# A change to a kernel

A Trainium2 kernel in raw Bass. Each change is traced through the code before it is run; then its result is given, and at the end why.

## The inputs

From the reference program:

~~~python
kernel_name = 'mk_cond_resid_d4_seqx_r4_5d671f'
~~~

The reference program's inputs, by name, type and shape:

~~~text
x: float32 [128, 64, 1024]
cond_128: float32 [128, 128]
fside_S_0: float32 [64]
L0_cond_weight: float32 [64, 16, 9]
L0_cond_c_weight: float32 [64, 128]
L1_cond_W0: float32 [128, 128]
L1_cond_b0: float32 [128]
L1_cond_W1: float32 [128, 128]
L1_cond_b1: float32 [128]
L1_cond_W2: float32 [128, 8]
L1_cond_b2: float32 [8]
L1_cond_weight: float32 [8, 64, 64, 1]
L1_cond_bias_k: float32 [8, 64]
L2_cond_W0: float32 [128, 128]
L2_cond_b0: float32 [128]
L2_cond_W1: float32 [128, 128]
L2_cond_b1: float32 [128]
L2_cond_W2: float32 [128, 8]
L2_cond_b2: float32 [8]
L2_cond_weight: float32 [8, 64, 64, 1]
L2_cond_bias_k: float32 [8, 64]
L3_cond_W0: float32 [128, 128]
L3_cond_b0: float32 [128]
L3_cond_W1: float32 [128, 128]
L3_cond_b1: float32 [128]
L3_cond_W2: float32 [128, 8]
L3_cond_b2: float32 [8]
L3_cond_weight: float32 [8, 64, 64, 1]
L3_cond_bias_k: float32 [8, 64]
~~~

## The kernel

This version passes the check below. Parts that the changes do not touch are left out, as marked.

~~~python
from contextlib import ExitStack
import numpy as np
import concourse.bass as bass
from concourse import mybir
F32 = mybir.dt.float32
F32R = mybir.dt.float32r
ALU = mybir.AluOpType
ACT = mybir.ActivationFunctionType
AX_X = mybir.AxisListType.X
B, C, L = 128, 64, 1024
G, CG = 4, 16
TAPS, PAD = 9, 4
PH = 8
J = L // PH
QP = PH // 2
JX = J + 1
S = 4
NQ = B // S
PR = S // 2
D = 128
K = 8
KR = K + 1
PARTS = 4
NL = 3
N = S * J
NH = C // 2
NG = 4
TG = NH // NG
NTAB = NL * TG
BIAS_TURNS = (5, 13)
BIAS_PRODUCTS = (7, 15)
CONV_AFTER = {3: (1, 0), 6: (1, 1), 9: (1, 2), 12: (1, 3), 16: (2, 0), 20: (2, 1)}
CH = 12
CW = NL * NH * 2 * C // CH
NET = dict(cond=B, w0=NL * D, b01=2 * NL, cw=C, fcol=1, w1=NL * D, w2=NL * K)
KEPT = dict(ident=128, parity=2)
ROW = dict(frow=C, b2=NL * K)
TOEP = dict(toep=2 * G * 128, eye_tap=2 * 128)
def columns(tile, widths):
    out, at = {}, 0
    for name, n in widths.items():
        out[name] = tile[:, at:at + n]
        at += n
    return out
def cond_resid_kernel(nc, x_h, net_h, kept_h, row_h, toep_h, mixrow_h, mats_h, out_h):
    with ExitStack() as ctx:
        def sb(name, shape, dt=F32):
            return ctx.enter_context(nc.sbuf_tensor(name, shape, dt))
        def sem(name):
            return ctx.enter_context(nc.semaphore(name))
        bank = [ctx.enter_context(nc.psum_tensor(f"bank{i}", [128, 512], F32)) for i in range(8)]
        conv_ps, mix_ps = bank[0:4], bank[4:6]
        pair_ps, comp_ps = bank[6], bank[7]
        table = [sb(f"table{n}", [128, B // 2, C]) for n in range(NL)]
        early = columns(table[2][:].rearrange("p b c -> p (b c)"), dict(net=sum(NET.values()), mixrow=NL * K * C))
        net = early["net"]
        mixrow = early["mixrow"][0:C + 1].rearrange("p (n m) -> p n m", n=NL)
        kept = sb("kept", [128, sum(KEPT.values())])
        row = sb("row", [1, sum(ROW.values())])
        part = columns(net, NET)
        cond, cw = part["cond"], part["cw"]
        ident, parity = columns(kept, KEPT).values()
        w0, w1, w2 = (part[n].rearrange("p (n m) -> p n m", n=NL) for n in ("w0", "w1", "w2"))
        b01 = part["b01"].rearrange("p (t n) -> p t n", t=2)
        fcol = part["fcol"][0:C, :]
        frow, b2 = columns(row, ROW).values()
        toep_hi = sb("toep_hi", [128, 2, G, 128], F32R)
        toep_lo = sb("toep_lo", [128, 2, G, 128], F32R)
        mixtab = sb("mixtab", [128, NL, NH, 2 * C], F32R)
        ones = sb("ones", [1, B])
        top = sb("top", [B, NL])
        expo = sb("expo", [B, NL, K])
        total = sb("total", [B, NL])
        recip = sb("recip", [B, NL])
        att = sb("att", [B, NL, K])
        att_pad = sb("att_pad", [B, NL, 128], F32R)
        att_parts = att_pad[:, :, 0:PARTS * KR].rearrange("b n (t k) -> b n t k", t=PARTS)
        att_t = sb("att_t", [128, NL, B], F32R)
        vrow = sb("vrow", [B, C])
        vcol = sb("vcol", [C + 1, B])
        vdup = sb("vdup", [B, G, 2, CG])
        beta = sb("beta", [128, B])
        x_sb = sb("x_sb", [128, 2, G, S, JX])
        x_hi = sb("x_hi", [128, 2, G, S, JX], F32R)
        x_lo = sb("x_lo", [128, 2, G, S, JX], F32R)
        conv_sb = sb("conv_sb", [128, 2, G, N])
        out_sb = sb("out_sb", [128, 2, S, QP * J])
        y_sb, y_hi, y_lo = (mixtab[:, n].rearrange("p (r h s) j -> p r h s j", r=2, h=QP) for n in range(NL))
        y_sb = y_sb.bitcast(F32)
        mats = x_sb[:, 1].rearrange("p g s j -> p (g s j)")[0:KR * CH, 0:CW]
        mats_hi = conv_sb[:, 1].rearrange("p g n -> p (g n)")[0:KR * CH, 0:CW].bitcast(F32R)
        mats_lo = out_sb[:, 0].rearrange("p s n -> p (s n)")[0:KR * CH, 0:CW].bitcast(F32R)
        second = columns(out_sb[:, 1].rearrange("p s n -> p (s n)"), dict(TOEP, hid1=NL * B, hid2=NL * B))
        toep, eye_tap = second["toep"], second["eye_tap"]
        toep_all = out_sb[:, 1].rearrange("p s n -> p (s n)")[:, 0:sum(TOEP.values())]
        hid1, hid2 = (second[n].rearrange("p (n b) -> p n b", n=NL) for n in ("hid1", "hid2"))
# ... lines 97 to 100 left out
        mix_f = sb("mix_f", [128, S * G, 2, CG])
        mix_hi = sb("mix_hi", [128, 2, S, 128], F32R)
        mix_lo = sb("mix_lo", [128, 2, S, 128], F32R)
        net_in, kept_in, toep_in, mats_in, mixrow_in, tab_in = (
            sem(n) for n in ("net_in", "kept_in", "toep_in", "mats_in", "mixrow_in", "tab_in"))
        mats_hi_set, mats_lo_set, parts_zero, parts_set = (
            sem(n) for n in ("mats_hi_set", "mats_lo_set", "parts_zero", "parts_set"))
        mixtab_zero = sem("mixtab_zero")
        x_in = [sem("x_in0"), sem("x_in1")]
        stored = [sem("stored0"), sem("stored1")]
        ones_set, toep_set, zeros_set = sem("ones_set"), sem("toep_set"), sem("zeros_set")
        hid1_ps, hid1_set, hid2_ps, hid2_set = sem("hid1_ps"), sem("hid1_set"), sem("hid2_ps"), sem("hid2_set")
        c0_ps, c0_set = sem("c0_ps"), sem("c0_set")
        logit_ps, centred, exp_set, att_set = sem("logit_ps"), sem("centred"), sem("exp_set"), sem("att_set")
        softmax_chain, bias_chain = sem("softmax_chain"), sem("bias_chain")
# ... lines 116 to 118 left out
        toep_hi_set, toep_lo_set = sem("toep_hi_set"), sem("toep_lo_set")
# ... lines 120 to 123 left out
        mixf_set, mixhi_set, mixlo_set = sem("mixf_set"), sem("mixhi_set"), sem("mixlo_set")
        mix_done, out_act, out_dve = sem("mix_done"), sem("out_act"), sem("out_dve")
        def shared(t):
            return t % 4 != 3
        def dve_banks(t):
            return sum(shared(u) for u in range(t))
        PEEL = 4
        def wait(eng, s, value):
            if not isinstance(value, int) or value > 0:
                eng.wait_ge(s, value)
        block = ctx.enter_context(nc.Block())
        @block.sync
        def _(sp):
            def load(q, par):
                sp.dma_start(x_sb[:, par].rearrange("p g s j -> p (g s j)"),
                             x_h[bass.ds(q * 128, 128), :]).then_inc(x_in[par], 16)
            def store(q, par):
                sp.wait_ge(out_act, 2 * q + 2)
                sp.wait_ge(out_dve, 2 * q + 2)
                sp.dma_start(out_h[bass.ds(q * 128, 128), :],
                             out_sb[:, par].rearrange("p s n -> p (s n)")).then_inc(stored[par], 16)
            def move(q, par, g):
                if g == 0:
                    wait(sp, ylo_set, q - 1)
                sp.wait_ge(conv_out, 4 * q + g + 1)
                sp.dma_start(y_sb[32 * g:32 * g + 32, par].rearrange("p h s j -> p h (s j)"),
                             conv_sb[:, par, g, :]).then_inc(moved[par], 16)
            sp.dma_start(net, net_h).then_inc(net_in, 16)
            sp.dma_start(kept[:], kept_h).then_inc(kept_in, 16)
            sp.dma_start(row[:], row_h).then_inc(net_in, 16)
            sp.dma_start(toep_all, toep_h).then_inc(toep_in, 16)
            sp.dma_start(mats, mats_h).then_inc(mats_in, 16)
            load(0, 0)
            sp.dma_start(mixrow, mixrow_h).then_inc(mixrow_in, 16)
            sp.wait_ge(mixtab_zero, 2)
            for i, (src, ready) in enumerate(((mats_hi, mats_hi_set), (mats_lo, mats_lo_set))):
                sp.wait_ge(ready, 1)
                for j in range(2):
                    rows = slice(KR * (2 * i + j), KR * (2 * i + j + 1))
                    dst = mixtab[rows].rearrange("k n c m -> k (n c m)").rearrange("k (c n) -> k c n", c=CH)
                    sp.dma_start(dst.bitcast(F32), src.bitcast(F32)).then_inc(tab_in, 16)
            load(1, 1)
            sp.wait_ge(xhi_set, 1)
            sp.wait_ge(xlo_set, 1)
            load(2, 0)
            sp.wait_ge(tab_ps, TG)
            for g in range(G):
                move(0, 0, g)
            def step(q, par):
                if not isinstance(q, int) or q + 2 < NQ:
                    sp.wait_ge(xhi_set, q + 1)
                    sp.wait_ge(xlo_set, q + 1)
                    load(q + 2, par)
                move(q, par, 0)
                if not isinstance(q, int) or q >= 3:
                    store(q - 3, 1 - par)
                for g in range(1, G):
                    move(q, par, g)
            for q in range(1, PEEL):
                step(q, q % 2)
            with sp.Fori(PEEL // 2, NQ // 2 - 1) as it:
                step(2 * it, 0)
                step(2 * it + 1, 1)
            step(NQ - 2, 0)
            step(NQ - 1, 1)
            for q in range(NQ - 3, NQ):
                store(q, q % 2)
            for par in range(2):
                sp.wait_ge(stored[par], 16 * (NQ // 2))
        @block.gpsimd
        def _(pool):
            nc.gpsimd.memset(mixtab[:, 1:].bitcast(F32), 0.0).then_inc(mixtab_zero, 1)
            nc.gpsimd.memset(ones[:], 1.0).then_inc(ones_set, 1)
            nc.gpsimd.memset(vcol[:], 1.0).then_inc(ones_set, 1)
            nc.gpsimd.memset(att_pad[:].bitcast(F32), 0.0).then_inc(parts_zero, 1)
            pool.wait_ge(parts_zero, 1)
            nc.gpsimd.memset(att_parts[:, :, 0::2, K:KR].bitcast(F32), 1.0).then_inc(parts_zero, 1)
            nc.gpsimd.memset(a2_diag[:], 0.0).then_inc(zeros_set, 1)
            nc.gpsimd.memset(a3_diag[:], 0.0).then_inc(zeros_set, 1)
            pool.wait_ge(zeros_set, 2)
            def lower_mats(q, par):
                wait(pool, a21_ps, q - 1)
                wait(pool, a3_in, 2 * q if not isinstance(q, int) or q > 1 else 0)
                here = bass.ds(PR * q, PR)
                wait(pool, pair_in, 3 * q)
                nc.gpsimd.tensor_copy(a1_pair[:, par], table[0][:, here, :]).then_inc(pair_in, 1)
                for h in range(2):
                    rows = slice(C * h, C * h + C)
                    pool.wait_ge(pair_in, 3 * q + h + 1)
                    nc.gpsimd.tensor_copy(a2_diag[rows, par, :, C * h:C * h + C],
                                          table[1][rows, here, :]).then_inc(pair_in, 1)
            def upper_mats(q, par):
                wait(pool, comp_done, q - 1)
                pool.wait_ge(pair_in, 3 * q + 3)
                here = bass.ds(PR * q, PR)
                for h in range(2):
                    rows = slice(C * h, C * h + C)
                    wait(pool, a3_in, 2 * q + h)
                    nc.gpsimd.tensor_copy(a3_diag[rows, par, :, C * h:C * h + C],
                                          table[2][rows, here, :]).then_inc(a3_in, 1)
            def tables_full(t):
                pool.wait_ge(tab_act, t)
                pool.wait_ge(tab_dve, dve_banks(t))
            tables_full(2 * TG)
            lower_mats(0, 0)
            lower_mats(1, 1)
            pool.wait_ge(pair_in, 6)
            tables_full(NTAB)
            upper_mats(0, 0)
            upper_mats(1, 1)
            def step(q, par):
                lower_mats(q, par)
                upper_mats(q, par)
            for q in range(2, PEEL):
                step(q, q % 2)
            with pool.Fori(PEEL // 2, NQ // 2) as it:
                step(2 * it, 0)
                step(2 * it + 1, 1)
        @block.tensor
        def _(pe):
            mm = nc.tensor.matmul
            def conv(q, par, g):
                if g == 0:
                    pe.wait_ge(xhi_set, q + 1)
                    pe.wait_ge(xlo_set, q + 1)
                wait(pe, conv_out, 4 * q + g - 3)
                o = conv_ps[g][:, :].rearrange("p (s j) -> p s j", s=S)
                for i, (w, v) in enumerate(((toep_hi, x_hi), (toep_lo, x_hi), (toep_hi, x_lo))):
                    for d in range(2):
                        last = mm(o, w[:, d, g, :], v[:, par, g, :, d:d + J], start=i + d == 0, stop=i + d == 3)
                last.then_inc(conv_done, 1)
            def compose_lower(q, par):
                pe.wait_ge(pair_in, 3 * q + 3)
                wait(pe, a21_set, 2 * q)
                for pr in range(PR):
                    last = mm(pair_ps[:, C * pr:C * pr + C], a2_diag[:, par, pr, :], a1_pair[:, par, pr, :],
                              start=True, stop=True)
                last.then_inc(a21_ps, 1)
            def compose_upper(q, par):
                pe.wait_ge(a21_set, 2 * q + 2)
                pe.wait_ge(a3_in, 2 * q + 2)
                wait(pe, mixf_set, 2 * q)
                for pr in range(PR):
                    last = mm(comp_ps[:, 128 * pr:128 * pr + 128],
                              a21_dup[:, par, pr].rearrange("p g r i -> p (g r i)"), a3_diag[:, par, pr, :],
                              start=True, stop=True)
                last.then_inc(comp_done, 1)
            def mix(q, par, s):
                if s == 0:
                    pe.wait_ge(yhi_set, q + 1)
                    pe.wait_ge(ylo_set, q + 1)
                    pe.wait_ge(mixlo_set, q + 1)
                wait(pe, out_dve if s % 2 else out_act, 2 * q + s // 2)
                m_hi, m_lo = mix_hi[:, par, s, :], mix_lo[:, par, s, :]
                v_hi, v_lo = y_hi[:, par, :, s, :], y_lo[:, par, :, s, :]
                o = mix_ps[s % 2][:, :].rearrange("p (h j) -> p h j", h=QP)
                mm(o, m_hi, v_hi, start=True, stop=False)
                mm(o, m_lo, v_hi, start=False, stop=False)
                mm(o, m_hi, v_lo, start=False, stop=True).then_inc(mix_done, 1)
            pe.wait_ge(net_in, 32)
            pe.wait_ge(ones_set, 2)
            for n in range(NL):
                last = mm(bank[4][:, B * n:B * n + B], w0[:, n, :], cond, start=True, stop=True)
            last.then_inc(hid1_ps, 1)
            mm(bank[5][:, 0:C], cond, cw, start=True, stop=False)
            mm(bank[5][:, 0:C], ones[:], frow, start=False, stop=True).then_inc(c0_ps, 1)
            mm(bank[6][0:C, 0:B], cw, cond, start=True, stop=True).then_inc(c0_ps, 1)
            pe.wait_ge(hid1_set, NL)
            for n in range(NL):
                last = mm(bank[7][:, B * n:B * n + B], w1[:, n, :], hid1[:, n, :], start=True, stop=True)
            last.then_inc(hid2_ps, 1)
            pe.wait_ge(hid2_set, NL)
            for n in range(NL):
                o = bank[4][:, K * n:K * n + K]
                mm(o, hid2[:, n, :], w2[:, n, :], start=True, stop=False)
                last = mm(o, ones[:], b2[:, K * n:K * n + K], start=False, stop=True)
            last.then_inc(logit_ps, 1)
            pe.wait_ge(toep_hi_set, 1)
            pe.wait_ge(toep_lo_set, 1)
            conv(0, 0, 0)
            conv(0, 0, 1)
            def bias_products(n):
                if n == 0:
                    pe.wait_ge(mixrow_in, 16)
                    pe.wait_ge(c0_set, 2)
                else:
                    pe.wait_ge(vcol_set, n)
                mm(bank[5][:, :], vcol[:], mixrow[:, n, :], start=True, stop=True).then_inc(prod_ps, 1)
            def bias_turn(n):
                pe.wait_ge(vrow_set, n + 1)
                nc.tensor.transpose(bank[5][0:C, 0:B], vrow[:], ident).then_inc(vcol_ps, 1)
            bias_products(0)
            pe.wait_ge(parts_set, 2)
            pe.wait_ge(kept_in, 16)
            for n in range(NL):
                last = nc.tensor.transpose(bank[7][:, B * n:B * n + B], att_pad[:, n, :].bitcast(F32), ident)
            last.then_inc(att_t_ps, 1)
            conv(0, 0, 2)
            conv(0, 0, 3)
            pe.wait_ge(att_t_set, 1)
            pe.wait_ge(tab_in, 16 * PARTS)
            t_bank = [bank[4], bank[6], bank[7]]
            for t in range(NTAB):
# ... lines 327 to 330 left out
                for i in range(NG):
                    last = mm(t_bank[t % 3][:, B * i:B * i + B], mixtab[:, n, NG * c + i, :], att_t[:, n, :],
                              start=True, stop=True)
                last.then_inc(tab_ps, 1)
                if t in CONV_AFTER:
                    q, g = CONV_AFTER[t]
# ... lines 337 to 346 left out
            nc.tensor.transpose(bank[5][:, 0:B], vdup[:].rearrange("b g r o -> b (g r o)"),
                                ident).then_inc(vcol_ps, 1)
            conv(2, 0, 2)
            conv(2, 0, 3)
            pe.wait_ge(tab_act, NTAB)
            pe.wait_ge(tab_dve, dve_banks(NTAB))
            compose_lower(0, 0)
            compose_upper(0, 0)
            compose_lower(1, 1)
            mix(0, 0, 0)
            pe.wait_ge(vcol_set, NL)
            mix(0, 0, 1)
            compose_upper(1, 1)
            mix(0, 0, 2)
            mix(0, 0, 3)
            def step(q, par):
                for g in range(G):
                    conv(q, par, g)
                    if g == 0:
                        compose_lower(q - 1, 1 - par)
                    mix(q - 2, par, g)
                    if g == 1:
                        compose_upper(q - 1, 1 - par)
            step(3, 1)
            with pe.Fori(PEEL // 2, NQ // 2) as it:
                step(2 * it, 0)
                step(2 * it + 1, 1)
# ... lines 374 to 382 left out
        def _(act):
            def x_high(q, it, par):
                act.wait_ge(x_in[par], 16 * it + 16)
                wait(act, conv_done, 4 * q - 4)
                nc.scalar.activation(x_hi[:, par].rearrange("p g s j -> p (g s j)"),
                                     x_sb[:, par].rearrange("p g s j -> p (g s j)"), ACT.Copy).then_inc(xhi_set, 1)
            def conv_copy(q, it, par, g):
                act.wait_ge(conv_done, 4 * q + g + 1)
                if g == 0:
                    wait(act, moved[par], 16 * G * it)
                nc.scalar.activation(conv_sb[:, par, g, :], conv_ps[g][:, :], ACT.Copy).then_inc(conv_out, 1)
            def a21_copy(q, par):
                act.wait_ge(a21_ps, q + 1)
                wait(act, comp_done, q - 1)
                for pr in range(PR):
                    src = pair_ps[:, C * pr:C * pr + C].rearrange("p (g o i) -> p g o i", g=G, o=1)
                    nc.scalar.activation(a21_dup[:, par, pr], src.to_broadcast([128, G, 2, CG]),
                                         ACT.Copy).then_inc(a21_set, 1)
            def mix_high(q, par):
                act.wait_ge(mixf_set, 2 * q + 2)
                nc.scalar.activation(mix_hi[:, par].rearrange("p s n -> p (s n)"),
                                     mix_f[:].rearrange("p a r o -> p (a r o)"), ACT.Copy).then_inc(mixhi_set, 1)
            def finish(q, it, par, s):
                act.wait_ge(mix_done, 4 * q + s + 1)
                if s == 0:
                    wait(act, stored[par], 16 * it)
                nc.scalar.activation(out_sb[:, par, s, :], mix_ps[s % 2][:, :], ACT.Identity,
                                     bias=beta[:, bass.ds(S * q + s, 1)]).then_inc(out_act, 1)
            act.wait_ge(hid1_ps, 1)
            for n in range(NL):
                nc.scalar.activation(hid1[:, n, :], bank[4][:, B * n:B * n + B], ACT.Gelu,
                                     bias=b01[:, 0, n:n + 1]).then_inc(hid1_set, 1)
            act.wait_ge(toep_set, 1)
            nc.scalar.activation(toep_hi[:].rearrange("p d g m -> p (d g m)"), toep,
                                 ACT.Copy).then_inc(toep_hi_set, 1)
            act.wait_ge(hid2_ps, 1)
            for n in range(NL):
                nc.scalar.activation(hid2[:, n, :], bank[7][:, B * n:B * n + B], ACT.Gelu,
                                     bias=b01[:, 1, n:n + 1]).then_inc(hid2_set, 1)
            act.wait_ge(mats_in, 16)
            nc.scalar.activation(mats_hi, mats, ACT.Copy).then_inc(mats_hi_set, 1)
            x_high(0, 0, 0)
            act.wait_ge(centred, 1)
            nc.scalar.activation(expo[:], expo[:], ACT.Exp).then_inc(exp_set, 1)
            conv_copy(0, 0, 0, 0)
            conv_copy(0, 0, 0, 1)
            act.wait_ge(att_t_ps, 1)
            nc.scalar.activation(att_t[:], bank[7][:, 0:NL * B].rearrange("k (n b) -> k n b", n=NL),
                                 ACT.Copy).then_inc(att_t_set, 1)
            conv_copy(0, 0, 0, 2)
            conv_copy(0, 0, 0, 3)
            x_high(1, 0, 1)
            def table_bank(t):
                n, c = divmod(t, TG)
                act.wait_ge(tab_ps, t + 1)
                for half in range(1 if shared(t) else 2):
                    src = t_bank[t % 3][C * half:C * half + C, :].rearrange("m (i p h) -> m p i h", i=NG, h=2)
                    at = NH * half + NG * c
                    for h in range(2):
                        last = nc.scalar.activation(table[n][C * h:C * h + C, :, at:at + NG],
                                                    src[:, :, :, h], ACT.Copy)
                last.then_inc(tab_act, 1)
            t_bank = [bank[4], bank[6], bank[7]]
            for t in range(NTAB):
                table_bank(t)
                if t - 1 in CONV_AFTER:
                    q, g = CONV_AFTER[t - 1]
                    conv_copy(q, q // 2, q % 2, g)
                if t == TG:
                    x_high(2, 1, 0)
                if t - 1 in BIAS_TURNS:
                    act.wait_ge(vcol_ps, BIAS_TURNS.index(t - 1) + 1)
                    nc.scalar.activation(vcol[0:C, :], bank[5][0:C, 0:B], ACT.Copy).then_inc(vcol_set, 1)
            a21_copy(0, 0)
            conv_copy(2, 1, 0, 2)
            conv_copy(2, 1, 0, 3)
            act.wait_ge(vcol_ps, NL)
            nc.scalar.activation(beta[:], bank[5][:, 0:B], ACT.Copy).then_inc(vcol_set, 1)
            x_high(3, 1, 1)
            mix_high(0, 0)
            a21_copy(1, 1)
            act.wait_ge(vcol_set, NL)
            finish(0, 0, 0, 0)
            mix_high(1, 1)
            finish(0, 0, 0, 2)
            def step(q, it, par, it_next):
                if not isinstance(q, int) or q + 1 < NQ:
                    x_high(q + 1, it_next, 1 - par)
                conv_copy(q, it, par, 0)
                a21_copy(q - 1, 1 - par)
                finish(q - 2, it - 1, par, 0)
                conv_copy(q, it, par, 1)
                conv_copy(q, it, par, 2)
                mix_high(q - 1, 1 - par)
                finish(q - 2, it - 1, par, 2)
                conv_copy(q, it, par, 3)
            step(3, 1, 1, 2)
            with act.Fori(PEEL // 2, NQ // 2 - 1) as it:
                step(2 * it, it, 0, it)
                step(2 * it + 1, it, 1, it + 1)
# ... lines 483 to 491 left out
        def _(dve):
            def x_low(q, par):
                dve.wait_ge(xhi_set, q + 1)
                wait(dve, conv_done, 4 * q - 4)
                nc.vector.tensor_tensor(x_lo[:, par].rearrange("p g s j -> p (g s j)"),
                                        x_sb[:, par].rearrange("p g s j -> p (g s j)"),
                                        x_hi[:, par].rearrange("p g s j -> p (g s j)").bitcast(F32),
                                        ALU.subtract).then_inc(xlo_set, 1)
            def y_high(q, it, par):
                dve.wait_ge(moved[par], 16 * G * it + 16 * G)
                wait(dve, mix_done, 4 * q - 4)
                v, hi = (t[:, par].rearrange("p h s j -> p (h s j)") for t in (y_sb, y_hi))
                nc.vector.tensor_copy(hi, v).then_inc(yhi_set, 1)
            def y_low(q, par):
                dve.wait_ge(yhi_set, q + 1)
                v, hi, lo = (t[:, par].rearrange("p h s j -> p (h s j)") for t in (y_sb, y_hi, y_lo))
                nc.vector.tensor_tensor(lo, v, hi.bitcast(F32), ALU.subtract).then_inc(ylo_set, 1)
            def mix_full(q):
                dve.wait_ge(comp_done, q + 1)
                src = comp_ps[:, 0:S * C].rearrange("p (a o) -> p a o", o=CG)
                for r in range(2):
                    nc.vector.tensor_scalar(mix_f[:, :, r, :], src, parity[:, r:r + 1], None,
                                            ALU.mult).then_inc(mixf_set, 1)
            def mix_low(q, par):
                dve.wait_ge(mixhi_set, q + 1)
                nc.vector.tensor_tensor(mix_lo[:, par].rearrange("p s n -> p (s n)"),
                                        mix_f[:].rearrange("p a r o -> p (a r o)"),
                                        mix_hi[:, par].rearrange("p s n -> p (s n)").bitcast(F32),
                                        ALU.subtract).then_inc(mixlo_set, 1)
            def finish(q, it, par, s):
                dve.wait_ge(mix_done, 4 * q + s + 1)
                if s == 1:
                    wait(dve, stored[par], 16 * it)
                nc.vector.tensor_scalar(out_sb[:, par, s, :], mix_ps[s % 2][:, :],
                                        beta[:, bass.ds(S * q + s, 1)], None, ALU.add).then_inc(out_dve, 1)
            def bias_sum(n):
                dve.wait_ge(prod_ps, n + 1)
                if n == 0:
                    dve.wait_ge(att_set, 1)
                for k in range(K):
                    if n + k:
                        dve.wait_ge(bias_chain, n * K + k)
                    ins = nc.vector.scalar_tensor_tensor(
                        out=vrow[:], in0=bank[5][:, C * k:C * k + C], scalar=att[:, n, k:k + 1], in1=vrow[:],
                        op0=ALU.mult, op1=ALU.add).then_inc(bias_chain, 1)
                dve.wait_ge(bias_chain, n * K + K)
                if n < NL - 1:
                    nc.vector.tensor_copy(top[:, 0:1], vrow[:, 0:1]).then_inc(vrow_set, 1)
                else:
                    src = vrow[:].rearrange("b (g o i) -> b g o i", g=G, o=1)
                    nc.vector.tensor_copy(vdup[:], src.to_broadcast([B, G, 2, CG])).then_inc(vrow_set, 1)
            nc.vector.memset(mixtab[:, 0].bitcast(F32), 0.0).then_inc(mixtab_zero, 1)
            dve.wait_ge(toep_in, 16)
            taps = toep.rearrange("p (d g m) -> p d g m", d=2, g=G)
            eyes = eye_tap.rearrange("p (d o m) -> p d o m", d=2, o=1)
            nc.vector.tensor_tensor(taps, taps, eyes.to_broadcast([128, 2, G, 128]), ALU.add).then_inc(toep_set, 1)
            dve.wait_ge(c0_ps, 2)
            nc.vector.tensor_copy(vrow[:], bank[5][:, 0:C]).then_inc(c0_set, 1)
            dve.wait_ge(ones_set, 2)
            nc.vector.tensor_scalar(vcol[0:C, :], bank[6][0:C, 0:B], fcol, None, ALU.add).then_inc(c0_set, 1)
            dve.wait_ge(toep_hi_set, 1)
            nc.vector.tensor_tensor(toep_lo[:].rearrange("p d g m -> p (d g m)"), toep,
                                    toep_hi[:].rearrange("p d g m -> p (d g m)").bitcast(F32),
                                    ALU.subtract).then_inc(toep_lo_set, 1)
            dve.wait_ge(mats_hi_set, 1)
            nc.vector.tensor_tensor(mats_lo, mats, mats_hi.bitcast(F32),
                                    ALU.subtract).then_inc(mats_lo_set, 1)
            x_low(0, 0)
            logits = bank[4][:, 0:NL * K].rearrange("b (n k) -> b n k", n=NL)
            dve.wait_ge(logit_ps, 1)
            nc.vector.tensor_reduce(top[:], logits, AX_X, ALU.max).then_inc(softmax_chain, 1)
            dve.wait_ge(softmax_chain, 1)
            nc.vector.tensor_tensor(expo[:], logits, top[:].unsqueeze(2).to_broadcast([B, NL, K]),
                                    ALU.subtract).then_inc(centred, 1)
            dve.wait_ge(exp_set, 1)
            nc.vector.tensor_reduce(total[:], expo[:], AX_X, ALU.add).then_inc(softmax_chain, 1)
            dve.wait_ge(softmax_chain, 2)
            nc.vector.reciprocal(recip[:], total[:]).then_inc(softmax_chain, 1)
            dve.wait_ge(softmax_chain, 3)
            nc.vector.tensor_tensor(att[:], expo[:], recip[:].unsqueeze(2).to_broadcast([B, NL, K]),
                                    ALU.mult).then_inc(att_set, 1)
            dve.wait_ge(parts_zero, 2)
            dve.wait_ge(att_set, 1)
            twice = att[:].unsqueeze(2).to_broadcast([B, NL, 2, K])
            high = att_parts[:, :, 0::2, 0:K]
            nc.vector.tensor_copy(high, twice).then_inc(parts_set, 1)
            dve.wait_ge(parts_set, 1)
            nc.vector.tensor_tensor(att_parts[:, :, 1::2, 0:K], twice, high.bitcast(F32),
                                    ALU.subtract).then_inc(parts_set, 1)
            bias_sum(0)
            x_low(1, 1)
            def table_bank(t):
                n, c = divmod(t, TG)
                dve.wait_ge(tab_ps, t + 1)
                src = t_bank[t % 3][C:2 * C, :].rearrange("m (i p h) -> m p i h", i=NG, h=2)
                at = NH + NG * c
                for h in range(2):
                    last = nc.vector.tensor_copy(table[n][C * h:C * h + C, :, at:at + NG], src[:, :, :, h])
                last.then_inc(tab_dve, 1)
            t_bank = [bank[4], bank[6], bank[7]]
            for t in range(NTAB):
                if shared(t):
                    table_bank(t)
                if t == TG + 1:
                    x_low(2, 0)
                if t - 1 in BIAS_PRODUCTS:
                    bias_sum(BIAS_PRODUCTS.index(t - 1) + 1)
            y_high(0, 0, 0)
            y_low(0, 0)
            x_low(3, 1)
            mix_full(0)
            mix_low(0, 0)
            dve.wait_ge(vcol_set, NL)
            finish(0, 0, 0, 1)
            y_high(1, 0, 1)
# ... lines 607 to 609 left out
            finish(0, 0, 0, 3)
            def step(q, it, par, it_prev):
                if not isinstance(q, int) or q + 1 < NQ:
                    x_low(q + 1, 1 - par)
                y_high(q - 1, it_prev, 1 - par)
                finish(q - 2, it - 1, par, 1)
                mix_full(q - 1)
                y_low(q - 1, 1 - par)
                mix_low(q - 1, 1 - par)
                finish(q - 2, it - 1, par, 3)
# ... lines 620 to 633 left out
def toeplitz(weight):
    w = weight.reshape(G, CG, CG, TAPS)
    out = np.zeros((CG, PH, 2, G, 2, CG, QP), weight.dtype)
    for p in range(PH):
        for n in range(PH):
            for d in range(2):
                tap = p + PH * d - n
                if 0 <= tap < TAPS:
                    out[:, p, d, :, n % 2, :, n // 2] = w[:, :, :, tap].transpose(2, 0, 1)
    return out.reshape(128, 2, G, 128)
def kernel(**inputs):
# ... lines 645 to 660 left out
    def table_rows(w, m_is_out):
        w = np.concatenate([w, eye[None]])
        w = w if m_is_out else w.transpose(0, 2, 1)
        return w.reshape(KR, C, 2, NH).transpose(0, 3, 2, 1)
    def pack(parts, widths):
        parts = [np.asarray(parts[n]).reshape(-1, w) for n, w in widths.items()]
        rows = max(len(p) for p in parts)
        return np.concatenate([np.pad(p, ((0, rows - len(p)), (0, 0))) for p in parts], 1)
    ws = [a[p + "weight"].reshape(K, C, C) for p in mixes]
    net = {
        "cond": a["cond_128"].T,
        "w0": np.stack([a[p + "W0"] for p in mixes], 1),
        "w1": np.stack([a[p + "W1"] for p in mixes], 1),
        "w2": np.stack([a[p + "W2"] for p in mixes], 1),
        "b01": np.stack([np.stack([a[p + b] for p in mixes], 1) for b in ("b0", "b1")], 1),
# ... lines 676 to 691 left out
    for name, v in arrays.items():
        v = np.ascontiguousarray(v)
        sent[f"in_{name}"] = v
        args.append(nc.dram_tensor(f"in_{name}", v.shape, mybir.dt.from_np(v.dtype), kind="ExternalInput").ap())
    args.append(nc.dram_tensor("out", (NQ * 128, S * QP * J), F32, kind="ExternalOutput").ap())
# ... lines 697 to 700 left out
~~~

## The check

Each version is built for the chip and then run in the instruction-level simulator with its race detector on. The run must end, and the outputs must be finite and agree with the reference within bounds. A version can fail by a data race, a semaphore race, a deadlock, NaN or inf, wrong values, a read of memory that it has not written, or a refusal by the build. The simulator fills memory that was never written with NaN and refuses most reads of bytes that still belong to an earlier tile. The race detector takes semaphore waits and drains, with what follows from them, as order. Queue order serves between TensorE's matmuls and transposes, except in the row-tile case below; on another engine it does not order a compute instruction's write after an earlier compute instruction's read, whatever the distance. It also counts as data races, when nothing orders them, two engines on one PSUM bank and 32-partition quadrant, reads included; two matmuls from different row tiles of one tiling mode into one bank and quadrant; and two Pool instructions in which different Q7 cores both read or both write the same 16 partitions, the cores being counted from each operand's start partition. A wait on an engine's compute instruction covers its earlier compute instructions. Most reads of SBUF or PSUM bytes last written under another tensor's name are refused, padding included.

## Change 1, to the kernel above

~~~diff
--- before.py
+++ after.py
@@ -29,10 +29,12 @@
 NTAB = NL * TG
 BIAS_TURNS = (5, 13)
 BIAS_PRODUCTS = (7, 15)
-CONV_AFTER = {3: (1, 0), 6: (1, 1), 9: (1, 2), 12: (1, 3), 16: (2, 0), 20: (2, 1)}
+CONV_AFTER = {0: (0, 1), 2: (0, 2), 4: (0, 3), 6: (1, 0), 8: (1, 1), 10: (1, 2), 12: (1, 3), 15: (2, 0), 18: (2, 1)}
+SPLIT_AT = {2: 1, 9: 2, 16: 3}
 CH = 12
 CW = NL * NH * 2 * C // CH
 NET = dict(cond=B, w0=NL * D, b01=2 * NL, cw=C, fcol=1, w1=NL * D, w2=NL * K)
+FIRST = NET["cond"] + NET["w0"] + NET["b01"]
 KEPT = dict(ident=128, parity=2)
 ROW = dict(frow=C, b2=NL * K)
 TOEP = dict(toep=2 * G * 128, eye_tap=2 * 128)
@@ -78,6 +80,7 @@
         att_t = sb("att_t", [128, NL, B], F32R)
         vrow = sb("vrow", [B, C])
         vcol = sb("vcol", [C + 1, B])
+        vadd = sb("vadd", [B, C])
         vdup = sb("vdup", [B, G, 2, CG])
         beta = sb("beta", [128, B])
         x_sb = sb("x_sb", [128, 2, G, S, JX])
@@ -101,8 +104,8 @@
         mix_f = sb("mix_f", [128, S * G, 2, CG])
         mix_hi = sb("mix_hi", [128, 2, S, 128], F32R)
         mix_lo = sb("mix_lo", [128, 2, S, 128], F32R)
-        net_in, kept_in, toep_in, mats_in, mixrow_in, tab_in = (
-            sem(n) for n in ("net_in", "kept_in", "toep_in", "mats_in", "mixrow_in", "tab_in"))
+        net0_in, net_in, kept_in, toep_in, mats_in, mixrow_in, tab_in = (
+            sem(n) for n in ("net0_in", "net_in", "kept_in", "toep_in", "mats_in", "mixrow_in", "tab_in"))
         mats_hi_set, mats_lo_set, parts_zero, parts_set = (
             sem(n) for n in ("mats_hi_set", "mats_lo_set", "parts_zero", "parts_set"))
         mixtab_zero = sem("mixtab_zero")
@@ -124,7 +127,7 @@
         mixf_set, mixhi_set, mixlo_set = sem("mixf_set"), sem("mixhi_set"), sem("mixlo_set")
         mix_done, out_act, out_dve = sem("mix_done"), sem("out_act"), sem("out_dve")
         def shared(t):
-            return t % 4 != 3
+            return t % 6 != 5
         def dve_banks(t):
             return sum(shared(u) for u in range(t))
         PEEL = 4
@@ -148,12 +151,13 @@
                 sp.wait_ge(conv_out, 4 * q + g + 1)
                 sp.dma_start(y_sb[32 * g:32 * g + 32, par].rearrange("p h s j -> p h (s j)"),
                              conv_sb[:, par, g, :]).then_inc(moved[par], 16)
-            sp.dma_start(net, net_h).then_inc(net_in, 16)
+            sp.dma_start(net[:, 0:FIRST], net_h[:, 0:FIRST]).then_inc(net0_in, 16)
+            sp.dma_start(net[:, FIRST:], net_h[:, FIRST:]).then_inc(net_in, 16)
+            sp.dma_start(row[:], row_h).then_inc(net_in, 16)
+            sp.dma_start(mats, mats_h).then_inc(mats_in, 16)
+            sp.dma_start(toep_all, toep_h).then_inc(toep_in, 16)
+            load(0, 0)
             sp.dma_start(kept[:], kept_h).then_inc(kept_in, 16)
-            sp.dma_start(row[:], row_h).then_inc(net_in, 16)
-            sp.dma_start(toep_all, toep_h).then_inc(toep_in, 16)
-            sp.dma_start(mats, mats_h).then_inc(mats_in, 16)
-            load(0, 0)
             sp.dma_start(mixrow, mixrow_h).then_inc(mixrow_in, 16)
             sp.wait_ge(mixtab_zero, 2)
             for i, (src, ready) in enumerate(((mats_hi, mats_hi_set), (mats_lo, mats_lo_set))):
@@ -192,9 +196,9 @@
                 sp.wait_ge(stored[par], 16 * (NQ // 2))
         @block.gpsimd
         def _(pool):
-            nc.gpsimd.memset(mixtab[:, 1:].bitcast(F32), 0.0).then_inc(mixtab_zero, 1)
             nc.gpsimd.memset(ones[:], 1.0).then_inc(ones_set, 1)
             nc.gpsimd.memset(vcol[:], 1.0).then_inc(ones_set, 1)
+            nc.gpsimd.memset(mixtab[:, 1:].bitcast(F32), 0.0).then_inc(mixtab_zero, 1)
             nc.gpsimd.memset(att_pad[:].bitcast(F32), 0.0).then_inc(parts_zero, 1)
             pool.wait_ge(parts_zero, 1)
             nc.gpsimd.memset(att_parts[:, :, 0::2, K:KR].bitcast(F32), 1.0).then_inc(parts_zero, 1)
@@ -280,28 +284,23 @@
                 mm(o, m_hi, v_hi, start=True, stop=False)
                 mm(o, m_lo, v_hi, start=False, stop=False)
                 mm(o, m_hi, v_lo, start=False, stop=True).then_inc(mix_done, 1)
+            pe.wait_ge(net0_in, 16)
+            for n in range(NL):
+                mm(bank[4][:, B * n:B * n + B], w0[:, n, :], cond, start=True, stop=True).then_inc(hid1_ps, 1)
             pe.wait_ge(net_in, 32)
+            for n in range(NL):
+                pe.wait_ge(hid1_set, n + 1)
+                mm(bank[7][:, B * n:B * n + B], w1[:, n, :], hid1[:, n, :], start=True, stop=True).then_inc(hid2_ps, 1)
             pe.wait_ge(ones_set, 2)
+            logits = bank[4][:, 0:NL * K]
+            mm(logits, ones[:], b2, start=True, stop=False)
             for n in range(NL):
-                last = mm(bank[4][:, B * n:B * n + B], w0[:, n, :], cond, start=True, stop=True)
-            last.then_inc(hid1_ps, 1)
+                pe.wait_ge(hid2_set, n + 1)
+                mm(logits[:, K * n:K * n + K], hid2[:, n, :], w2[:, n, :], start=False,
+                   stop=n == NL - 1).then_inc(logit_ps, 1)
             mm(bank[5][:, 0:C], cond, cw, start=True, stop=False)
             mm(bank[5][:, 0:C], ones[:], frow, start=False, stop=True).then_inc(c0_ps, 1)
             mm(bank[6][0:C, 0:B], cw, cond, start=True, stop=True).then_inc(c0_ps, 1)
-            pe.wait_ge(hid1_set, NL)
-            for n in range(NL):
-                last = mm(bank[7][:, B * n:B * n + B], w1[:, n, :], hid1[:, n, :], start=True, stop=True)
-            last.then_inc(hid2_ps, 1)
-            pe.wait_ge(hid2_set, NL)
-            for n in range(NL):
-                o = bank[4][:, K * n:K * n + K]
-                mm(o, hid2[:, n, :], w2[:, n, :], start=True, stop=False)
-                last = mm(o, ones[:], b2[:, K * n:K * n + K], start=False, stop=True)
-            last.then_inc(logit_ps, 1)
-            pe.wait_ge(toep_hi_set, 1)
-            pe.wait_ge(toep_lo_set, 1)
-            conv(0, 0, 0)
-            conv(0, 0, 1)
             def bias_products(n):
                 if n == 0:
                     pe.wait_ge(mixrow_in, 16)
@@ -312,14 +311,15 @@
             def bias_turn(n):
                 pe.wait_ge(vrow_set, n + 1)
                 nc.tensor.transpose(bank[5][0:C, 0:B], vrow[:], ident).then_inc(vcol_ps, 1)
-            bias_products(0)
             pe.wait_ge(parts_set, 2)
             pe.wait_ge(kept_in, 16)
             for n in range(NL):
                 last = nc.tensor.transpose(bank[7][:, B * n:B * n + B], att_pad[:, n, :].bitcast(F32), ident)
             last.then_inc(att_t_ps, 1)
-            conv(0, 0, 2)
-            conv(0, 0, 3)
+            bias_products(0)
+            pe.wait_ge(toep_hi_set, 1)
+            pe.wait_ge(toep_lo_set, 1)
+            conv(0, 0, 0)
             pe.wait_ge(att_t_set, 1)
             pe.wait_ge(tab_in, 16 * PARTS)
             t_bank = [bank[4], bank[6], bank[7]]
@@ -347,27 +347,29 @@
             nc.tensor.transpose(bank[5][:, 0:B], vdup[:].rearrange("b g r o -> b (g r o)"),
                                 ident).then_inc(vcol_ps, 1)
             conv(2, 0, 2)
-            conv(2, 0, 3)
             pe.wait_ge(tab_act, NTAB)
             pe.wait_ge(tab_dve, dve_banks(NTAB))
             compose_lower(0, 0)
+            conv(2, 0, 3)
             compose_upper(0, 0)
             compose_lower(1, 1)
+            conv(3, 1, 0)
             mix(0, 0, 0)
             pe.wait_ge(vcol_set, NL)
             mix(0, 0, 1)
             compose_upper(1, 1)
             mix(0, 0, 2)
             mix(0, 0, 3)
-            def step(q, par):
+            def step(q, par, done=0):
                 for g in range(G):
-                    conv(q, par, g)
+                    if g >= done:
+                        conv(q, par, g)
                     if g == 0:
                         compose_lower(q - 1, 1 - par)
                     mix(q - 2, par, g)
                     if g == 1:
                         compose_upper(q - 1, 1 - par)
-            step(3, 1)
+            step(3, 1, done=1)
             with pe.Fori(PEEL // 2, NQ // 2) as it:
                 step(2 * it, 0)
                 step(2 * it + 1, 1)
@@ -408,30 +410,26 @@
                     wait(act, stored[par], 16 * it)
                 nc.scalar.activation(out_sb[:, par, s, :], mix_ps[s % 2][:, :], ACT.Identity,
                                      bias=beta[:, bass.ds(S * q + s, 1)]).then_inc(out_act, 1)
-            act.wait_ge(hid1_ps, 1)
             for n in range(NL):
+                act.wait_ge(hid1_ps, n + 1)
+                if n == 0:
+                    act.wait_ge(net0_in, 16)
                 nc.scalar.activation(hid1[:, n, :], bank[4][:, B * n:B * n + B], ACT.Gelu,
                                      bias=b01[:, 0, n:n + 1]).then_inc(hid1_set, 1)
+            for n in range(NL):
+                act.wait_ge(hid2_ps, n + 1)
+                nc.scalar.activation(hid2[:, n, :], bank[7][:, B * n:B * n + B], ACT.Gelu,
+                                     bias=b01[:, 1, n:n + 1]).then_inc(hid2_set, 1)
             act.wait_ge(toep_set, 1)
             nc.scalar.activation(toep_hi[:].rearrange("p d g m -> p (d g m)"), toep,
                                  ACT.Copy).then_inc(toep_hi_set, 1)
-            act.wait_ge(hid2_ps, 1)
-            for n in range(NL):
-                nc.scalar.activation(hid2[:, n, :], bank[7][:, B * n:B * n + B], ACT.Gelu,
-                                     bias=b01[:, 1, n:n + 1]).then_inc(hid2_set, 1)
-            act.wait_ge(mats_in, 16)
-            nc.scalar.activation(mats_hi, mats, ACT.Copy).then_inc(mats_hi_set, 1)
-            x_high(0, 0, 0)
             act.wait_ge(centred, 1)
             nc.scalar.activation(expo[:], expo[:], ACT.Exp).then_inc(exp_set, 1)
-            conv_copy(0, 0, 0, 0)
-            conv_copy(0, 0, 0, 1)
+            x_high(0, 0, 0)
             act.wait_ge(att_t_ps, 1)
             nc.scalar.activation(att_t[:], bank[7][:, 0:NL * B].rearrange("k (n b) -> k n b", n=NL),
                                  ACT.Copy).then_inc(att_t_set, 1)
-            conv_copy(0, 0, 0, 2)
-            conv_copy(0, 0, 0, 3)
-            x_high(1, 0, 1)
+            conv_copy(0, 0, 0, 0)
             def table_bank(t):
                 n, c = divmod(t, TG)
                 act.wait_ge(tab_ps, t + 1)
@@ -448,27 +446,29 @@
                 if t - 1 in CONV_AFTER:
                     q, g = CONV_AFTER[t - 1]
                     conv_copy(q, q // 2, q % 2, g)
-                if t == TG:
-                    x_high(2, 1, 0)
+                if t in SPLIT_AT:
+                    q = SPLIT_AT[t]
+                    x_high(q, q // 2, q % 2)
                 if t - 1 in BIAS_TURNS:
                     act.wait_ge(vcol_ps, BIAS_TURNS.index(t - 1) + 1)
                     nc.scalar.activation(vcol[0:C, :], bank[5][0:C, 0:B], ACT.Copy).then_inc(vcol_set, 1)
+            conv_copy(2, 1, 0, 2)
             a21_copy(0, 0)
-            conv_copy(2, 1, 0, 2)
             conv_copy(2, 1, 0, 3)
             act.wait_ge(vcol_ps, NL)
             nc.scalar.activation(beta[:], bank[5][:, 0:B], ACT.Copy).then_inc(vcol_set, 1)
-            x_high(3, 1, 1)
+            a21_copy(1, 1)
             mix_high(0, 0)
-            a21_copy(1, 1)
+            conv_copy(3, 1, 1, 0)
             act.wait_ge(vcol_set, NL)
             finish(0, 0, 0, 0)
             mix_high(1, 1)
             finish(0, 0, 0, 2)
-            def step(q, it, par, it_next):
+            def step(q, it, par, it_next, done=0):
                 if not isinstance(q, int) or q + 1 < NQ:
                     x_high(q + 1, it_next, 1 - par)
-                conv_copy(q, it, par, 0)
+                if not done:
+                    conv_copy(q, it, par, 0)
                 a21_copy(q - 1, 1 - par)
                 finish(q - 2, it - 1, par, 0)
                 conv_copy(q, it, par, 1)
@@ -476,7 +476,7 @@
                 mix_high(q - 1, 1 - par)
                 finish(q - 2, it - 1, par, 2)
                 conv_copy(q, it, par, 3)
-            step(3, 1, 1, 2)
+            step(3, 1, 1, 2, done=1)
             with act.Fori(PEEL // 2, NQ // 2 - 1) as it:
                 step(2 * it, it, 0, it)
                 step(2 * it + 1, it, 1, it + 1)
@@ -526,43 +526,40 @@
                                         beta[:, bass.ds(S * q + s, 1)], None, ALU.add).then_inc(out_dve, 1)
             def bias_sum(n):
                 dve.wait_ge(prod_ps, n + 1)
-                if n == 0:
-                    dve.wait_ge(att_set, 1)
-                for k in range(K):
-                    if n + k:
-                        dve.wait_ge(bias_chain, n * K + k)
-                    ins = nc.vector.scalar_tensor_tensor(
-                        out=vrow[:], in0=bank[5][:, C * k:C * k + C], scalar=att[:, n, k:k + 1], in1=vrow[:],
-                        op0=ALU.mult, op1=ALU.add).then_inc(bias_chain, 1)
-                dve.wait_ge(bias_chain, n * K + K)
+                terms = mix_f[:].rearrange("b g r i -> b (g r i)").rearrange("b (k c) -> b k c", k=K)
+                nc.vector.tensor_tensor(terms, bank[5][:, :].rearrange("b (k c) -> b k c", k=K),
+                                        att[:, n, :].unsqueeze(2).to_broadcast([B, K, C]),
+                                        ALU.mult).then_inc(bias_chain, 1)
+                dve.wait_ge(bias_chain, 3 * n + 1)
+                nc.vector.tensor_reduce(vadd[:], terms.rearrange("b k c -> b c k"), AX_X,
+                                        ALU.add).then_inc(bias_chain, 1)
+                dve.wait_ge(bias_chain, 3 * n + 2)
+                nc.vector.tensor_tensor(vrow[:], vrow[:], vadd[:], ALU.add).then_inc(bias_chain, 1)
+                dve.wait_ge(bias_chain, 3 * n + 3)
                 if n < NL - 1:
                     nc.vector.tensor_copy(top[:, 0:1], vrow[:, 0:1]).then_inc(vrow_set, 1)
                 else:
                     src = vrow[:].rearrange("b (g o i) -> b g o i", g=G, o=1)
                     nc.vector.tensor_copy(vdup[:], src.to_broadcast([B, G, 2, CG])).then_inc(vrow_set, 1)
             nc.vector.memset(mixtab[:, 0].bitcast(F32), 0.0).then_inc(mixtab_zero, 1)
+            dve.wait_ge(mats_in, 16)
+            nc.vector.tensor_copy(mats_hi, mats).then_inc(mats_hi_set, 1)
+            dve.wait_ge(mats_hi_set, 1)
+            nc.vector.tensor_tensor(mats_lo, mats, mats_hi.bitcast(F32), ALU.subtract).then_inc(mats_lo_set, 1)
             dve.wait_ge(toep_in, 16)
             taps = toep.rearrange("p (d g m) -> p d g m", d=2, g=G)
             eyes = eye_tap.rearrange("p (d o m) -> p d o m", d=2, o=1)
             nc.vector.tensor_tensor(taps, taps, eyes.to_broadcast([128, 2, G, 128]), ALU.add).then_inc(toep_set, 1)
-            dve.wait_ge(c0_ps, 2)
-            nc.vector.tensor_copy(vrow[:], bank[5][:, 0:C]).then_inc(c0_set, 1)
-            dve.wait_ge(ones_set, 2)
-            nc.vector.tensor_scalar(vcol[0:C, :], bank[6][0:C, 0:B], fcol, None, ALU.add).then_inc(c0_set, 1)
+            logits = bank[4][:, 0:NL * K].rearrange("b (n k) -> b n k", n=NL)
+            dve.wait_ge(logit_ps, NL)
+            nc.vector.tensor_reduce(top[:], logits, AX_X, ALU.max).then_inc(softmax_chain, 1)
+            dve.wait_ge(softmax_chain, 1)
+            nc.vector.tensor_tensor(expo[:], logits, top[:].unsqueeze(2).to_broadcast([B, NL, K]),
+                                    ALU.subtract).then_inc(centred, 1)
             dve.wait_ge(toep_hi_set, 1)
             nc.vector.tensor_tensor(toep_lo[:].rearrange("p d g m -> p (d g m)"), toep,
                                     toep_hi[:].rearrange("p d g m -> p (d g m)").bitcast(F32),
                                     ALU.subtract).then_inc(toep_lo_set, 1)
-            dve.wait_ge(mats_hi_set, 1)
-            nc.vector.tensor_tensor(mats_lo, mats, mats_hi.bitcast(F32),
-                                    ALU.subtract).then_inc(mats_lo_set, 1)
-            x_low(0, 0)
-            logits = bank[4][:, 0:NL * K].rearrange("b (n k) -> b n k", n=NL)
-            dve.wait_ge(logit_ps, 1)
-            nc.vector.tensor_reduce(top[:], logits, AX_X, ALU.max).then_inc(softmax_chain, 1)
-            dve.wait_ge(softmax_chain, 1)
-            nc.vector.tensor_tensor(expo[:], logits, top[:].unsqueeze(2).to_broadcast([B, NL, K]),
-                                    ALU.subtract).then_inc(centred, 1)
             dve.wait_ge(exp_set, 1)
             nc.vector.tensor_reduce(total[:], expo[:], AX_X, ALU.add).then_inc(softmax_chain, 1)
             dve.wait_ge(softmax_chain, 2)
@@ -578,8 +575,13 @@
             dve.wait_ge(parts_set, 1)
             nc.vector.tensor_tensor(att_parts[:, :, 1::2, 0:K], twice, high.bitcast(F32),
                                     ALU.subtract).then_inc(parts_set, 1)
+            dve.wait_ge(c0_ps, 2)
+            nc.vector.tensor_copy(vrow[:], bank[5][:, 0:C]).then_inc(c0_set, 1)
+            dve.wait_ge(ones_set, 2)
+            nc.vector.tensor_scalar(vcol[0:C, :], bank[6][0:C, 0:B], fcol, None, ALU.add).then_inc(c0_set, 1)
+            x_low(0, 0)
+            dve.wait_ge(c0_set, 2)
             bias_sum(0)
-            x_low(1, 1)
             def table_bank(t):
                 n, c = divmod(t, TG)
                 dve.wait_ge(tab_ps, t + 1)
@@ -592,13 +594,14 @@
             for t in range(NTAB):
                 if shared(t):
                     table_bank(t)
-                if t == TG + 1:
-                    x_low(2, 0)
+                if t - 1 in SPLIT_AT:
+                    q = SPLIT_AT[t - 1]
+                    x_low(q, q % 2)
+                if t == NTAB - 3:
+                    y_high(0, 0, 0)
                 if t - 1 in BIAS_PRODUCTS:
                     bias_sum(BIAS_PRODUCTS.index(t - 1) + 1)
-            y_high(0, 0, 0)
             y_low(0, 0)
-            x_low(3, 1)
             mix_full(0)
             mix_low(0, 0)
             dve.wait_ge(vcol_set, NL)
~~~

### Trace

1. The diff in order.
- `CONV_AFTER` is rescheduled, and `SPLIT_AT` and `FIRST` are added.
- `vadd` [128, 64] and `net0_in` are added; `shared(t)` becomes `t % 6 != 5`.
- SP: the `net` load is split in two, the small loads are reordered.
- Pool: the `mixtab` memset moves after `ones` and `vcol`.
- PE: hid1 (bank 4), hid2 (bank 7) and logits (bank 4) increment per matmul. The logit bias comes first, over 24 columns. The first convs and `bias_products(0)` move.
- PE tail: `conv(2,0,3)` and `conv(3,1,0)` move, with `done=1`.
- ACT: waits per `n` on `hid1_ps` and `hid2_ps`; `mats_hi` leaves ACT; x_high and conv copies move.
- DVE: `bias_sum` becomes multiply, reduce, add through `mix_f` and `vadd`; mats, toep, softmax and c0 are reordered; `y_high(0, 0, 0)` moves into the table loop.

2. The `net` split: FIRST = 128 + 384 + 6 = 518, covering cond, w0 and b01. PE waits `net0_in` 16 before hid1. ACT waits `net0_in` 16 before reading b01. cw, w1, w2 and row are read on PE after `net_in` 32. `fcol` is read on DVE after `c0_ps` 2, which follows that wait. These reads are covered.

3. hid1 on bank 4. PE: `mm(bank[4][:, B * n:B * n + B], ...).then_inc(hid1_ps, 1)` for n = 0, 1, 2, with nothing waited between trips. ACT: `act.wait_ge(hid1_ps, n + 1)`, then an activation reading `bank[4][:, B * n:B * n + B]`.
   - n = 0: PE writes columns 0:128 and `hid1_ps` = 1. ACT may start reading 0:128 of bank 4 on partitions 0:128.
   - n = 1: PE writes columns 128:256 of bank 4 on the same partitions. Does any wait put ACT's n = 0 read before or after this write? PE's next wait is `net_in` 32, after all three matmuls, and its first `hid1_set` wait is later still. ACT's n = 0 read waited only for value 1, so it does not follow the n = 1 matmul.
   - n = 2: PE writes 256:384, likewise unordered with ACT's reads of n = 0 and n = 1.
   Three fp32 blocks of 512 B each lie within one 2 KiB bank, all four quadrants. Disjoint columns do not separate them: the Trainium skill's PSUM page says two engines on one bank and quadrant collide whichever bytes they touch. The ACT wait on `net0_in` gives no order against PE. The former version incremented only from `last`, after all three, which closed this pair. This is an unordered bank conflict.

4. hid2 on bank 7. PE's n = 1 matmul waits `hid1_set` 2, and n = 2 waits `hid1_set` 3. ACT issues all three hid1 activations, then reads bank 7 for n = 0 after `hid2_ps` 1. The n = 2 matmul follows `hid1_set` 3, which precedes nothing on ACT's hid2 read; that read needs only `hid2_ps` 1. So the n = 2 write of bank 7 and ACT's n = 0 read are unordered too. The same fault occurs a second time.

5. Logits. Does the group's start clear live data? `mm(logits, ones[:], b2, start=True, stop=False)` follows PE's `hid1_set` 3, so ACT has left bank 4. The bias sets the bits of columns 0:24; the later `start=False` matmuls add in their own 8 columns each. DVE reads after `logit_ps` 3, so neither the value nor the bank suffers here.

6. `bias_sum`. K·C = 512 equals `mix_f`'s 16·2·16 elements, so the view fits. Chain values are 3n+1, 3n+2, 3n+3: 1 to 3, 4 to 6, 7 to 9, matching the increments. `terms` is written before it is reduced, and `vadd` before it is added. `vrow` is written by the c0 copy and `dve.wait_ge(c0_set, 2)` stands before `bias_sum(0)`. One PSUM tensor input (bank 5) is legal.

7. A cycle in the preamble? DVE reaches `centred` after mats, toep and logits. ACT finishes hid2 and `toep_hi`, then Exp. DVE then sets att and `parts_set` 2; PE transposes into bank 7. ACT's x_high(0) needs only the x load. DVE's c0 work needs `c0_ps`, issued by PE before that wait. `bias_products(0)` then meets `c0_set` 2 and DVE's `bias_sum(0)` follows. No cycle appears. The table's left-out lines on PE cannot be followed.

8. Mats. `mats_hi` and `mats_lo` are now both DVE's, with `mats_hi_set` waited between. SP's copies wait on both sets before `load(1, 1)` overwrites `x_sb[:, 1]`. That is closed.

9. `y_high(0, 0, 0)` at t = 21 writes `mixtab[:, 1]`. `shared(21)` holds (21 % 6 = 3), so DVE has waited `tab_ps` 22, past the last table-1 matmul at t = 15. `y_low(0, 0)` writes `mixtab[:, 2]` after DVE's last printed table wait, `tab_ps` 23; the t = 23 matmuls read that slice. The change leaves t = 23 unshared as before, and PE lines are left out, so this carries no weight in the verdict.

10. Weighing. Steps 3 and 4 show PE writing a PSUM bank while ACT may read it on the same quadrants, with no wait in either direction; the hid1 pair comes first and needs no special schedule, since nothing printed between the matmuls could order it. The operands added look legal and the preamble has no cycle, so neither refusal nor deadlock should precede it. The forecast is a data race on bank 4 during the first layer.

Verdict before the run: it fails with a data race (chance of passing: 4 in 100).

### Result

The version was refused by the build.

~~~text
AssertionError: ran out of SBUF while allocating tensor mix_lo (dt.float32r[128, 2, 4, 128]); need 4096B, have 3904B (base=225440, top=229344)
  line 700, in kernel: cond_resid_kernel(nc, *args)
  line 106, in cond_resid_kernel: mix_lo = sb("mix_lo", [128, 2, S, 128], F32R)
  line 50, in sb: return ctx.enter_context(nc.sbuf_tensor(name, shape, dt))
~~~

## Why change 1 failed

Another version passed the same check. Against the failing version:

~~~diff
--- before.py
+++ after.py
@@ -53,6 +53,7 @@
         bank = [ctx.enter_context(nc.psum_tensor(f"bank{i}", [128, 512], F32)) for i in range(8)]
         conv_ps, mix_ps = bank[0:4], bank[4:6]
         pair_ps, comp_ps = bank[6], bank[7]
+        hid1_bank, hid2_bank = (bank[4], bank[6], bank[7]), bank[1:4]
         table = [sb(f"table{n}", [128, B // 2, C]) for n in range(NL)]
         early = columns(table[2][:].rearrange("p b c -> p (b c)"), dict(net=sum(NET.values()), mixrow=NL * K * C))
         net = early["net"]
@@ -80,7 +81,6 @@
         att_t = sb("att_t", [128, NL, B], F32R)
         vrow = sb("vrow", [B, C])
         vcol = sb("vcol", [C + 1, B])
-        vadd = sb("vadd", [B, C])
         vdup = sb("vdup", [B, G, 2, CG])
         beta = sb("beta", [128, B])
         x_sb = sb("x_sb", [128, 2, G, S, JX])
@@ -93,6 +93,7 @@
         mats = x_sb[:, 1].rearrange("p g s j -> p (g s j)")[0:KR * CH, 0:CW]
         mats_hi = conv_sb[:, 1].rearrange("p g n -> p (g n)")[0:KR * CH, 0:CW].bitcast(F32R)
         mats_lo = out_sb[:, 0].rearrange("p s n -> p (s n)")[0:KR * CH, 0:CW].bitcast(F32R)
+        vadd = out_sb[:, 0].rearrange("p s n -> p (s n)")[:, CW:CW + C]
         second = columns(out_sb[:, 1].rearrange("p s n -> p (s n)"), dict(TOEP, hid1=NL * B, hid2=NL * B))
         toep, eye_tap = second["toep"], second["eye_tap"]
         toep_all = out_sb[:, 1].rearrange("p s n -> p (s n)")[:, 0:sum(TOEP.values())]
@@ -286,11 +287,11 @@
                 mm(o, m_hi, v_lo, start=False, stop=True).then_inc(mix_done, 1)
             pe.wait_ge(net0_in, 16)
             for n in range(NL):
-                mm(bank[4][:, B * n:B * n + B], w0[:, n, :], cond, start=True, stop=True).then_inc(hid1_ps, 1)
+                mm(hid1_bank[n][:, 0:B], w0[:, n, :], cond, start=True, stop=True).then_inc(hid1_ps, 1)
             pe.wait_ge(net_in, 32)
             for n in range(NL):
                 pe.wait_ge(hid1_set, n + 1)
-                mm(bank[7][:, B * n:B * n + B], w1[:, n, :], hid1[:, n, :], start=True, stop=True).then_inc(hid2_ps, 1)
+                mm(hid2_bank[n][:, 0:B], w1[:, n, :], hid1[:, n, :], start=True, stop=True).then_inc(hid2_ps, 1)
             pe.wait_ge(ones_set, 2)
             logits = bank[4][:, 0:NL * K]
             mm(logits, ones[:], b2, start=True, stop=False)
@@ -414,11 +415,11 @@
                 act.wait_ge(hid1_ps, n + 1)
                 if n == 0:
                     act.wait_ge(net0_in, 16)
-                nc.scalar.activation(hid1[:, n, :], bank[4][:, B * n:B * n + B], ACT.Gelu,
+                nc.scalar.activation(hid1[:, n, :], hid1_bank[n][:, 0:B], ACT.Gelu,
                                      bias=b01[:, 0, n:n + 1]).then_inc(hid1_set, 1)
             for n in range(NL):
                 act.wait_ge(hid2_ps, n + 1)
-                nc.scalar.activation(hid2[:, n, :], bank[7][:, B * n:B * n + B], ACT.Gelu,
+                nc.scalar.activation(hid2[:, n, :], hid2_bank[n][:, 0:B], ACT.Gelu,
                                      bias=b01[:, 1, n:n + 1]).then_inc(hid2_set, 1)
             act.wait_ge(toep_set, 1)
             nc.scalar.activation(toep_hi[:].rearrange("p d g m -> p (d g m)"), toep,
@@ -531,10 +532,10 @@
                                         att[:, n, :].unsqueeze(2).to_broadcast([B, K, C]),
                                         ALU.mult).then_inc(bias_chain, 1)
                 dve.wait_ge(bias_chain, 3 * n + 1)
-                nc.vector.tensor_reduce(vadd[:], terms.rearrange("b k c -> b c k"), AX_X,
+                nc.vector.tensor_reduce(vadd, terms.rearrange("b k c -> b c k"), AX_X,
                                         ALU.add).then_inc(bias_chain, 1)
                 dve.wait_ge(bias_chain, 3 * n + 2)
-                nc.vector.tensor_tensor(vrow[:], vrow[:], vadd[:], ALU.add).then_inc(bias_chain, 1)
+                nc.vector.tensor_tensor(vrow[:], vrow[:], vadd, ALU.add).then_inc(bias_chain, 1)
                 dve.wait_ge(bias_chain, 3 * n + 3)
                 if n < NL - 1:
                     nc.vector.tensor_copy(top[:, 0:1], vrow[:, 0:1]).then_inc(vrow_set, 1)
~~~

The message gives the arithmetic. When the build reaches `mix_lo = sb("mix_lo", [128, 2, S, 128], F32R)`, base is 225440 and top is 229344, so 3904 B remain. `mix_lo` needs 2·4·128·4 = 4096 B, and is 192 B short.

The change allocates one new SBUF tensor, `vadd = sb("vadd", [B, C])`, which is 64·4 = 256 B per partition. Without it 4160 B would remain, and `mix_lo` would fit with 64 B over. The new `net0_in` is a semaphore and takes no SBUF.

The rule, that all `sb` tensors must end below the top, comes from the message. The Trainium skill's SBUF page gives 224 KiB per partition, less 16 KiB of scratch.

The repair deletes that allocation and makes `vadd` the view `out_sb[:, 0]...[:, CW:CW + C]`. With CW = 1024 these are columns 1024 to 1087 of 2048, next to `mats_lo` in columns 0 to 1023. The view is written by the reduce before the add reads it. The next printed write there, ACT's `finish(0, 0, 0, 2)`, follows `act.wait_ge(vcol_set, NL)`. This cures the shortage.

On a chip. The build refuses this version, so no program exists and nothing reaches a chip.

The trace in hindsight. No step added up SBUF. Step 1 noted "`vadd` [128, 64]", and step 10 said refusal should not come first because the added operands "look legal"; legality of operands says nothing of space.

The sum was within reach. The printed tensors, with `a1_pair`, the two diag tensors and `a21_dup` sized from their uses (1024 + 3·2048 = 7168 B), total 212940 B with `vadd` and `mix_lo`. Against the page's about 208 KiB that leaves no clear margin, even before any rounding of small tensors such as `top` (12 B) or `kept` (520 B). The sum shows that any margin is too thin to pass unchecked.

Steps 3 and 4 describe a second fault, not run because the build stopped first. ACT's reads of banks 4 and 7 are unordered with PE's later writes there. Step 4 understated it: the n = 1 matmul, waiting only `hid1_set` 2, is unordered with the n = 0 read as well. The passing version does not have it: `hid1_bank` and `hid2_bank` give each n its own bank.

Step 9 left open a hazard that is not there. `y_low(0, 0)` writes only the par 0 half of `mixtab[:, 2]`, indices 0 to 15 of its 32, and the t = 23 matmuls (n = 2, c = 7) read indices 28 to 31.

To carry over. When a change adds even a small SBUF tensor to a kernel whose buffers nearly fill the partition, add up every allocation in bytes, rounding included, and compare it with the limit before tracing order.
